# Reordering of the Vector engine's per-slot work in the attention pipeline: PV sums and reciprocal, probability split, and normalising multiply

A Trainium2 kernel in raw Bass, reviewed for correctness before it was run.

## The reference

~~~python
import numpy as np
import jax
import jax.numpy as jnp
def _softmax(x, axis=-1):
    return jax.nn.softmax(x, axis=axis)
def _gelu(x):
    return jax.nn.gelu(x, approximate=True)
def _silu(x):
    return jax.nn.silu(x)
def _sigmoid(x):
    return jax.nn.sigmoid(x)
def _layernorm(x, axis=-1, eps=1e-05):
    m = jnp.mean(x, axis=axis, keepdims=True)
    v = jnp.var(x, axis=axis, keepdims=True)
    return (x - m) / jnp.sqrt(v + eps)
def _scatter_add(tgt, idx, src, axis=0):
    return tgt.at[idx].add(src)
def _segment_sum(src, seg, n):
    return jax.ops.segment_sum(src, seg, n)
kernel_name = 'mk_flamingo_gated_d1_seqx_r8_0a4924'
def setup_inputs(seed: int=0):
    np.random.seed(seed)
    _w = jnp.asarray
    def _rec_inputs():
        import jax
        import jax.numpy as jnp
        _rk = jax.random.key(seed)
        x = 7.22e-05 + 1 * jax.random.normal(jax.random.fold_in(_rk, 1), (8, 128, 256), jnp.float32)
        _lenS = 128 - jax.random.randint(jax.random.fold_in(_rk, 7), (8,), 0, max(1, 128 // 4) + 1, jnp.int32)
        _lenS2 = 128 - jax.random.randint(jax.random.fold_in(_rk, 8), (8,), 0, max(1, 128 // 4) + 1, jnp.int32)
        _ctx_512P = jax.random.normal(jax.random.fold_in(_rk, 11), (8, 16, 64), jnp.float32)
        _ctx_512c = jax.random.dirichlet(jax.random.fold_in(_rk, 511), 0.3 * jnp.ones((16,), jnp.float32), (8, 128))
        _ctx_512t = jnp.einsum('bsk,bkd->bsd', _ctx_512c, _ctx_512P)
        _ctx_512t = _ctx_512t * jax.lax.rsqrt(jnp.mean(jnp.square(_ctx_512t)) + 1e-12) * 0.953939
        ctx_512 = -0.000514642 + 1.00011 * (_ctx_512t + 0.3 * jax.random.normal(jax.random.fold_in(_rk, 611), (8, 128, 64), jnp.float32))
        _g = jax.random.normal(jax.random.fold_in(_rk, 9001), (2, 1), jnp.float32)
        _g = jnp.sign(_g) * jnp.maximum(jnp.abs(_g), 1.0) + (_g == 0) * 1.0
        g_xattn = _g[0]
        g_ffn = _g[1]
        return (x, ctx_512, g_xattn, g_ffn)
    x, ctx_512, g_xattn, g_ffn = _rec_inputs()
    def _L0_xattn_setup():
        import jax, jax.numpy as jnp
        import numpy as np
        B, S, H, NH, L = (2, 256, 256, 16, 64)
        HD = H // NH
        key = jax.random.key(seed)
        k1, k2, k3, k4, k5 = jax.random.split(key, 5)
        scale = 0.02
        return {'q': jax.random.normal(k1, (B, S, H), dtype=jnp.float32), 'latent_kv': jax.random.normal(k2, (B, S, L), dtype=jnp.float32), 'Wq': jax.random.normal(k3, (H, H), dtype=jnp.float32) * scale, 'Wkv_expand': jax.random.normal(k4, (2 * H, L), dtype=jnp.float32) * scale, 'Wout': jax.random.normal(k5, (H, H), dtype=jnp.float32) * scale}
    _L0_xattn_all = _L0_xattn_setup()
    _L0_xattn_in = {k: v for k, v in _L0_xattn_all.items() if k in ('Wq', 'Wkv_expand', 'Wout')}
    del _L0_xattn_all
    def _L0_ffn_setup():
        import jax, jax.numpy as jnp
        import numpy as np
        B, T, D = (4, 256, 256)
        E = 8
        K = 2
        F = 1024 // (E // 2)
        key = jax.random.key(seed)
        ks = jax.random.split(key, 5)
        s_in = 1.0 / np.sqrt(D)
        s_mid = 1.0 / np.sqrt(F)
        x = jax.random.normal(ks[0], (B, T, D), dtype=jnp.float32)
        Wr = jax.random.normal(ks[1], (D, E), dtype=jnp.float32) * s_in
        Wg = jax.random.normal(ks[2], (E, D, F), dtype=jnp.float32) * s_in
        Wu = jax.random.normal(ks[3], (E, D, F), dtype=jnp.float32) * s_in
        Wd = jax.random.normal(ks[4], (E, F, D), dtype=jnp.float32) * s_mid
        return {'x': x, 'Wr': Wr, 'Wg': Wg, 'Wu': Wu, 'Wd': Wd}
    _L0_ffn_all = _L0_ffn_setup()
    _L0_ffn_in = {k: v for k, v in _L0_ffn_all.items() if k in ('Wr', 'Wg', 'Wu', 'Wd')}
    del _L0_ffn_all
    return {'x': x, 'ctx_512': ctx_512, 'g_xattn': g_xattn, 'g_ffn': g_ffn, 'L0_xattn_Wq': _L0_xattn_in['Wq'], 'L0_xattn_Wkv_expand': _L0_xattn_in['Wkv_expand'], 'L0_xattn_Wout': _L0_xattn_in['Wout'], 'L0_ffn_Wr': _L0_ffn_in['Wr'], 'L0_ffn_Wg': _L0_ffn_in['Wg'], 'L0_ffn_Wu': _L0_ffn_in['Wu'], 'L0_ffn_Wd': _L0_ffn_in['Wd']}
def reference(x, ctx_512, g_xattn, g_ffn, L0_xattn_Wq, L0_xattn_Wkv_expand, L0_xattn_Wout, L0_ffn_Wr, L0_ffn_Wg, L0_ffn_Wu, L0_ffn_Wd):
    import jax
    import jax.numpy as jnp
    def _L0_xattn_ref(q, latent_kv, Wq, Wkv_expand, Wout):
        import jax, jax.numpy as jnp
        import numpy as np
        B, S, H, NH, L = (2, 256, 256, 16, 64)
        HD = H // NH
        b, sq, _ = q.shape
        sk = latent_kv.shape[1]
        qp = q @ Wq.T
        kv = latent_kv @ Wkv_expand.T
        k, v = jnp.split(kv, 2, axis=-1)
        qh = qp.reshape(b, sq, NH, HD).transpose(0, 2, 1, 3)
        kh = k.reshape(b, sk, NH, HD).transpose(0, 2, 1, 3)
        vh = v.reshape(b, sk, NH, HD).transpose(0, 2, 1, 3)
        inv_sqrt_d = 1.0 / jnp.sqrt(jnp.float32(HD))
        scores = jnp.einsum('bhqd,bhkd->bhqk', qh, kh) * inv_sqrt_d
        causal = jnp.tril(jnp.ones((sq, sk), dtype=bool))
        scores = jnp.where(causal, scores, jnp.finfo(scores.dtype).min)
        attn = jax.nn.softmax(scores, axis=-1)
        out = jnp.einsum('bhqk,bhkd->bhqd', attn, vh)
        out = out.transpose(0, 2, 1, 3).reshape(b, sq, H)
        return out @ Wout.T
    def _L0_ffn_ref(x, Wr, Wg, Wu, Wd):
        import jax, jax.numpy as jnp
        import numpy as np
        B, T, D = (4, 256, 256)
        E = 8
        K = 2
        F = 1024 // (E // 2)
        probs = jax.nn.softmax(x @ Wr, axis=-1)
        topk_w, topk_idx = jax.lax.top_k(probs, K)
        topk_w = topk_w / jnp.sum(topk_w, axis=-1, keepdims=True)
        output = jnp.zeros_like(x)
        for i in range(E):
            sel = topk_idx == i
            w_i = jnp.sum(topk_w * sel.astype(x.dtype), axis=-1, keepdims=True)
            h = jax.nn.silu(x @ Wg[i]) * (x @ Wu[i])
            e_out = h @ Wd[i]
            output = output + w_i * e_out
        return output
    x = x + jnp.tanh(g_xattn[0]) * _L0_xattn_ref(_layernorm(x, axis=-1), ctx_512, L0_xattn_Wq, L0_xattn_Wkv_expand, L0_xattn_Wout)
    x = x + jnp.tanh(g_ffn[0]) * _L0_ffn_ref(_layernorm(x, axis=-1), L0_ffn_Wr, L0_ffn_Wg, L0_ffn_Wu, L0_ffn_Wd)
    return x
_drawn_inputs = setup_inputs
def setup_inputs(seed=0):
    import zlib
    import numpy as np
    out = dict(_drawn_inputs(seed))
    spreads = {}
    factors = {'L0_xattn_Wq': 39.376}
    for name, (base, spread) in spreads.items():
        noise = np.random.default_rng([zlib.crc32(name.encode()), seed]).standard_normal(out[name].shape)
        drawn = base * np.exp(spread * noise) if base else spread * noise
        out[name] = jnp.asarray(drawn.astype(out[name].dtype))
    for name, factor in factors.items():
        out[name] = (out[name] * factor).astype(out[name].dtype)
    return out
~~~

## The kernel before

This version passed the check below.

Parts that the change does not touch are left out, as marked.

~~~python
from contextlib import ExitStack
import concourse.bass as bass
from concourse import mybir
ALU = mybir.AluOpType
ACT = mybir.ActivationFunctionType
AX_X = mybir.AxisListType.X
F32 = mybir.dt.float32
F32R = mybir.dt.float32r
BF16 = mybir.dt.bfloat16
F16 = mybir.dt.float16
U32 = mybir.dt.uint32
P = 128
MASKED = -3.0e38
EPS = 1e-5
def build_gated_block(nc, x, ctxT, g_attn, g_ffn, WqT, WkvT, WoT, Wr, Wgu, Wd, consts, consts16, out):
    NTOK, D = x.shape
    L = ctxT.shape[0]
    NB = NTOK // P
    KC = D // P
    HD = 16
    NH = D // HD
    HPC = P // HD
    E, _, F2 = Wgu.shape
    GH = 4
    GPB = NH // GH
    NG = NB * GPB
    SLOTS = 2 * GPB
    VW = 3 * HD + 2
    BANK = 512
    WPE = KC * F2 + KC * D
    PIECE = 512
    PIECES = WPE // PIECE
    TOPK = 2
    NTILES = TOPK * NB + E - 1
    ROUNDS = (NTILES + 1) // SLOTS
    QSCALE = HD ** -0.5
    PSCALE = 4096.0
    ROUND = 1.5 * 2.0 ** 23
    assert L * 2 == P and D == KC * P and F2 == 2 * D and NB == 8 and E == 8 and (NTILES + 1) % SLOTS == 0
    with ExitStack() as ctx:
        def sb(name, shape, dt=F32):
            return ctx.enter_context(nc.sbuf_tensor(name, shape, dt))
        def sem(name):
            return ctx.enter_context(nc.semaphore(name))
        ps = ctx.enter_context(nc.psum_tensor("ps", [P, 8, BANK], F32))
# ... lines 46 to 51 left out
        W = sb("W", [P, E, 2, WPE], F32R)
# ... lines 53 to 83 left out
        J = NTILES + 1
        tile_expert = sb("tile_expert", [P, J], U32)
        idx = sb("idx", [P, 2, J], U32)
        xnd = nc.dram_tensor("xnd", (NTOK, D), F32, kind="Internal").ap()
        yout = nc.dram_tensor("yout", (TOPK * NTOK + NTILES * P, D), F32, kind="Internal").ap()
# ... lines 89 to 103 left out
        NQ = 4 * NTOK
# ... lines 105 to 141 left out
        NA = TOPK * NB * P
# ... lines 143 to 189 left out
        ROUTER_SLOT = NG + 2
        QUARTER = NTOK // 4
        FILL_P0, FILL_TAIL, FILL_MOE = 12, 12, 10
        TAIL = X2T_OUT_LAG - GPB + 1
        PREFETCHES = 16 * (HPC + 1)
        def due(i, s, lag, step=1, last=NG):
            n = s - lag
            if n % step:
                return False
            return not isinstance(i, int) or 0 <= SLOTS * i + n < last
        def last_lag(lag, i, s):
            early = isinstance(i, int) and i > 0 and s >= (4 if lag == X2T_LAG else 3)
            return lag - 1 if early else lag
# ... lines 203 to 207 left out
        X_LAG, GU_LAG, H_LAG, Y_LAG, SEND_LAG = 0, 1, 2, 3, 7
        def tile_due(i, s, lag):
            return not isinstance(i, int) or 1 <= SLOTS * i + s - lag <= NTILES
        def tile_past(i, s, lag, back):
            return not isinstance(i, int) or SLOTS * i + s - lag > back
        HALF = NTOK // 2
        JOBS = []
# ... lines 215 to 223 left out
        def _(sp):
# ... lines 225 to 240 left out
            def prefetch(u, b):
                for j in range(HPC):
                    rows = slice(HD * j, HD * j + HD)
                    sp.dma_start(f(kbd[rows, u, :, j, :]), f(kT[rows, :, bass.ts(b, P)])).then_inc(kq_loaded[u], 16)
                sp.dma_start(f(qb[:, u, :, :]), f(qT[:, :, bass.ts(b, P)])).then_inc(kq_loaded[u], 16)
# ... lines 246 to 261 left out
            def feed(i):
                if not isinstance(i, int) or i > 1:
                    store(2 * i - 4, 0)
                sp.wait_ge(scores_done, SLOTS * i - GPB)
                prefetch(0, 2 * i)
                if not isinstance(i, int) or i > 1:
                    sp.wait_ge(w_split, PIECES * (2 * i - 3))
                load_expert(2 * i - 2, 0)
                if not isinstance(i, int) or i > 1:
                    store(2 * i - 3, 1)
                sp.wait_ge(scores_done, SLOTS * i)
                prefetch(1, 2 * i + 1)
                if not isinstance(i, int) or i > 1:
                    sp.wait_ge(w_split, PIECES * (2 * i - 2))
                load_expert(2 * i - 1, 1)
# ... lines 277 to 288 left out
            for q in range(2):
                part = slice(q * NB // 2, (q + 1) * NB // 2)
                for k in range(TOPK):
                    sp.dma_start(yk[:, k, part, :], yout_v[k, :, part, :]).then_inc(yk_in[k][q], 16)
            for t in range(NB):
                q, n = t // (NB // 2), t % (NB // 2)
# ... lines 295 to 301 left out
        def _(pool):
# ... lines 303 to 318 left out
            nc.gpsimd.tensor_tensor(wq[:, 1], rawq, f(wq[:, 0]), ALU.subtract).then_inc(wq_split, 1)
            nc.gpsimd.memset(vx[:, :, :, 3 * HD:VW], 1.0).then_inc(ones_set, 1)
            nc.gpsimd.memset(f(kbd[:, 1, :, :, :]), 0.0).then_inc(kbd_zeroed, 1)
            for pair in range(NB // 2):
# ... lines 323 to 325 left out
                pool.wait_ge(v2_done, pair + 1)
                r = vres[:, pair % 2, :].rearrange("p (g d) -> p g d", d=HD)
                v = vx[:, 2 * pair:2 * pair + 2, :, :].rearrange("p b h w -> p (b h) w")
                nc.gpsimd.tensor_tensor(v[:, :, 2 * HD:3 * HD], r, v[:, :, HD:2 * HD],
                                        ALU.subtract).then_inc(v3_done, 1)
            pool.wait_ge(wr_hi, 1)
            nc.gpsimd.tensor_tensor(wr[:, 1], wrr[:, :, :], f(wr[:, 0]), ALU.subtract).then_inc(wr_split, 1)
            def split_piece(e, n, slot, count):
                part = slice(PIECE * n, PIECE * n + PIECE)
                src = stage[:, slot, part]
                hi = W[:, bass.ds(e, 1), 0, part].rearrange("p e w -> p (e w)")
                lo = W[:, bass.ds(e, 1), 1, part].rearrange("p e w -> p (e w)")
                nc.gpsimd.tensor_tensor(hi, src, one[:, :].to_broadcast([P, PIECE]), ALU.mult).then_inc(w_hi, 1)
                pool.wait_ge(w_hi, count)
                nc.gpsimd.tensor_tensor(lo, src, f(hi), ALU.subtract).then_inc(w_split, 1)
            PIECE_SLOTS = {2: (0,), 3: (1,), 4: (2,), 6: (3,), 7: (4, 5)}
            def body(i, slots):
                for s in slots:
                    if due(i, s, last_lag(POW_LAG, i, s), GPB):
                        n = (s - last_lag(POW_LAG, i, s)) // GPB
                        u = n % 2
                        b = 2 * i + n
                        pool.wait_ge(squares2, b + 1)
                        nc.gpsimd.tensor_tensor(mv2[:, u, 1:2], mv2[:, u, 1:2], d_eps, ALU.add).then_inc(eps2, 1)
                        pool.wait_ge(eps2, b + 1)
                        nc.gpsimd.tensor_tensor(mv2[:, u, 1:2], mv2[:, u, 1:2], mhalf[:, 0, :], ALU.pow).then_inc(rsum2, 1)
# ... lines 352 to 391 left out
            for q in range(2):
                t = (q + 1) * NB // 2 - 1
                pool.wait_ge(add0_done, t + 1)
                pool.wait_ge(weighted, q + 1)
                nc.gpsimd.tensor_tensor(xs[:, t, :], xs[:, t, :], ys[:, t, :], ALU.add).then_inc(last_done, 1)
        @block.scalar
        def _(act):
# ... lines 399 to 405 left out
            def second_part(pair):
                act.wait_ge(job_lo, job("v", pair))
                v = vx[:, 2 * pair:2 * pair + 2, :, :].rearrange("p b h w -> p (b h) w")
                nc.scalar.copy(v[:, :, HD:2 * HD], vres[:, pair % 2, :].rearrange("p (g d) -> p g d", d=HD)
                               ).then_inc(v2_done, 1)
            for n, (kind, a, hf) in enumerate(JOBS):
                bank = ps[:, n % 8, :]
                act.wait_ge(job_done, n + 1)
                if kind == "k":
                    op = nc.scalar.copy(kT[:, a, bass.ts(hf, HALF)], bank)
                elif kind == "q":
                    op = nc.scalar.activation(qT[:, a, bass.ts(hf, HALF)], bank, ACT.Copy, scale=QSCALE)
                elif kind == "t":
                    op = nc.scalar.copy(xT[:, 0, :, bass.ts(a, 2 * P)], bank.rearrange("p (c t) -> p c t", c=KC))
                else:
                    v = vx[:, 2 * a:2 * a + 2, :, :].rearrange("p b h w -> p (b h) w")
                    op = nc.scalar.copy(v[:, :, 0:HD], bank.rearrange("p (g d) -> p g d", d=HD))
                op.then_inc(job_hi, 1)
                for pair in range(NB // 2):
# ... lines 425 to 432 left out
            def body(i, slots):
                for s in slots:
                    if due(i, s, EVICT_LAG):
                        n = s - EVICT_LAG
                        act.wait_ge(turned, SLOTS * i + n + 1)
                        if not isinstance(i, int) or SLOTS * i + n >= 2:
                            act.wait_ge(pv_done, SLOTS * i + n - 1)
                        nc.scalar.activation(pth[:, n % 2, :], ps[:, 2 + n % 2, :], ACT.Copy,
                                             scale=PSCALE).then_inc(pth_done, 1)
                    if due(i, s, last_lag(SQUARES_LAG, i, s), GPB):
                        n = (s - last_lag(SQUARES_LAG, i, s)) // GPB
                        act.wait_ge(mean2, 2 * i + n + 1)
                        nc.scalar.activation(junk[:, :], nrm[:, 2 + n % 2, :], ACT.Square, bias=nm2[:, n % 2, :],
                                             accum_out=mv2[:, n % 2, 1:2]).then_inc(squares2, 1)
                    if due(i, s, last_lag(ATT_LO_LAG, i, s), GPB):
                        n = (s - last_lag(ATT_LO_LAG, i, s)) // GPB
                        act.wait_ge(attT_done, 2 * i + n + 1)
                        if not isinstance(i, int) or 2 * i + n >= 1:
                            act.wait_ge(oproj_done, 2 * i + n)
                        nc.scalar.copy(rT[:, 0, 0], ps[:, 6, 0:KC * P].rearrange("p (c t) -> p c t", c=KC)
                                       ).then_inc(attT_hi, 1)
                    if due(i, s, 0):
                        act.wait_ge(negm_done, SLOTS * i + s + 1)
                        if not isinstance(i, int) or i > 0 or s >= 2:
                            act.wait_ge(turned, SLOTS * i + s - 1)
                        else:
# ... lines 459 to 463 left out
                        op.then_inc(exp_done, 1)
                    if due(i, s, last_lag(X2T_OUT_LAG, i, s), GPB):
                        n = (s - last_lag(X2T_OUT_LAG, i, s)) // GPB
                        act.wait_ge(x2T_done, 2 * i + n + 2)
# ... lines 468 to 517 left out
        def _(dve):
            nc.vector.memset(f(kbd[:, 0, :, :, :]), 0.0).then_inc(kbd_zeroed, 1)
            def statistics(half):
# ... lines 521 to 528 left out
                t = bass.ts(half, NB // 2)
                nc.vector.tensor_scalar(mv[:, t, 1:2], mv[:, t, 1:2], EPS, None, ALU.add).then_inc(eps1, 1)
            def normalise(half):
                dve.wait_ge(rstd1, half + 1)
# ... lines 533 to 541 left out
            statistics(1)
            def job_low(n):
                kind, a, hf = JOBS[n]
                bank = ps[:, n % 8, :]
                dve.wait_ge(job_hi, n + 1)
                if kind == "k":
                    half = bass.ts(hf, HALF)
                    op = nc.vector.tensor_tensor(kT[:, KC + a, half], bank, f(kT[:, a, half]), ALU.subtract)
                elif kind == "q":
                    half = bass.ts(hf, HALF)
                    op = nc.vector.scalar_tensor_tensor(qT[:, KC + a, half], bank, QSCALE, f(qT[:, a, half]),
                                                        ALU.mult, ALU.subtract)
                elif kind == "t":
                    op = nc.vector.tensor_tensor(xT[:, 1, :, bass.ts(a, 2 * P)], bank.rearrange("p (c t) -> p c t", c=KC),
                                                 f(xT[:, 0, :, bass.ts(a, 2 * P)]), ALU.subtract)
                else:
                    if a >= 2:
                        dve.wait_ge(v3_done, a - 1)
                    v = vx[:, 2 * a:2 * a + 2, :, :].rearrange("p b h w -> p (b h) w")
                    op = nc.vector.tensor_tensor(vres[:, a % 2, :].rearrange("p (g d) -> p g d", d=HD),
                                                 bank.rearrange("p (g d) -> p g d", d=HD), v[:, :, 0:HD], ALU.subtract)
                op.then_inc(job_lo, 1)
            for n in range(len(JOBS)):
                if n == job("q", 0, 0) - 1:
                    normalise(1)
                job_low(n)
            def normalise2(i, s):
                if due(i, s, last_lag(NORM2_LAG, i, s), GPB):
                    n = (s - last_lag(NORM2_LAG, i, s)) // GPB
                    b, u = 2 * i + n, n % 2
                    dve.wait_ge(rstd2_done, b + 1)
                    if not isinstance(i, int) or b >= 2:
                        dve.wait_ge(x2T_done, b + 1)
                    nc.vector.tensor_scalar(nrm[:, u, :], nrm[:, 2 + u, :], nm2[:, u, :], rstd2[:, u, :],
                                            ALU.add, ALU.mult).then_inc(norm2, 1)
            def body(i, slots):
                for s in slots:
                    if due(i, s, 0):
                        dve.wait_ge(scores_done, SLOTS * i + s + 1)
                        if not isinstance(i, int) or i > 0 or s >= 2:
                            dve.wait_ge(exp_done, SLOTS * i + s - 1)
                        nc.vector.tensor_reduce(negm[:, s % 2, :], ps[:, s % 2, :].rearrange("p (h k) -> p h k", h=GH),
                                                AX_X, ALU.max, negate=True).then_inc(negm_done, 1)
                    if not isinstance(i, int):
                        normalise2(i, s)
                    if due(i, s, EVICT_LAG):
                        n = s - EVICT_LAG
                        dve.wait_ge(pth_done, SLOTS * i + n + 1)
                        if not isinstance(i, int) or SLOTS * i + n >= 2:
                            dve.wait_ge(pv_done, SLOTS * i + n - 1)
                        nc.vector.scalar_tensor_tensor(ptl[:, n % 2, :], ps[:, 2 + n % 2, :], PSCALE,
                                                       pth[:, n % 2, :], ALU.mult, ALU.subtract).then_inc(ptl_done, 1)
                    for part, lag in ((0, HALF0_LAG), (1, HALF1_LAG)):
                        if due(i, s, lag, GPB):
                            n = (s - lag) // GPB
                            half = 2 * (2 * i + n) + part
                            bank = ps[:, 4 + part, :].rearrange("p (h w) -> p h w", w=64)
                            o = slice(P * part, P * part + P)
                            dve.wait_ge(pv_done, GPB * (2 * i + n) + 2 * part + 2)
                            nc.vector.tensor_reduce(attr[:, o].rearrange("p (h d) -> p h d", d=HD),
                                                    bank[:, :, 0:3 * HD].rearrange("p h (c d) -> p h d c", c=3),
                                                    AX_X, ALU.add).then_inc(sums_done, 1)
                            nc.vector.reciprocal(rinv[:, :].unsqueeze(2),
                                                 bank[:, :, 3 * HD:3 * HD + 1]).then_inc(sums_done, 1)
                            dve.wait_ge(sums_done, 2 * half + 2)
                            if not isinstance(i, int) or 2 * i + n >= 1:
                                dve.wait_ge(attT_done, 2 * i + n)
                            nc.vector.tensor_tensor(att[:, o].rearrange("p (h d) -> p h d", d=HD),
                                                    attr[:, o].rearrange("p (h d) -> p h d", d=HD),
                                                    rinv[:, :].unsqueeze(2).to_broadcast([P, HPC, HD]),
                                                    ALU.mult).then_inc(att_done, 1)
                    if isinstance(i, int):
                        normalise2(i, s)
                    if due(i, s, last_lag(ATT_LO_LAG, i, s), GPB):
                        n = (s - last_lag(ATT_LO_LAG, i, s)) // GPB
                        dve.wait_ge(attT_hi, 2 * i + n + 1)
                        if not isinstance(i, int) or 2 * i + n >= 1:
                            dve.wait_ge(oproj_done, 2 * i + n)
                        nc.vector.tensor_tensor(rT[:, 0, 1], ps[:, 6, 0:KC * P].rearrange("p (c t) -> p c t", c=KC),
                                                f(rT[:, 0, 0]), ALU.subtract).then_inc(attT_lo, 1)
                    if due(i, s, last_lag(X1_LAG, i, s), GPB):
                        n = (s - last_lag(X1_LAG, i, s)) // GPB
                        b, u = 2 * i + n, n % 2
                        xb = xs[:, bass.ds(b, 1), :].rearrange("p b d -> p (b d)")
                        dve.wait_ge(oproj_done, b + 1)
                        if isinstance(i, int) and 2 * i + n == 0:
                            dve.wait_ge(tg_set, 1)
                        if not isinstance(i, int) or b >= 2:
                            dve.wait_ge(xn_stored[u], 32 + 32 * (i + n // 2))
                        nc.vector.scalar_tensor_tensor(nrm[:, 2 + u, :], ps[:, 7, 0:D], tg[:, 0:1], xb, ALU.mult, ALU.add,
                                                       accum_out=mv2[:, u, 0:1]).then_inc(x1_done, 1)
                        dve.wait_ge(x1_done, b + 1)
                        nc.vector.tensor_scalar(nm2[:, u, :], mv2[:, u, 0:1], -1.0 / D, None, ALU.mult).then_inc(mean2, 1)
                    if due(i, s, last_lag(X2T_OUT_LAG, i, s), GPB):
                        n = (s - last_lag(X2T_OUT_LAG, i, s)) // GPB
                        b = 2 * i + n
                        dve.wait_ge(x2T_hi, b + 1)
                        nc.vector.tensor_tensor(xT[:, 1, :, bass.ts(b, P)],
                                                ps[:, 6, 0:KC * P].rearrange("p (c t) -> p c t", c=KC),
                                                f(xT[:, 0, :, bass.ts(b, P)]), ALU.subtract).then_inc(x2T_lo, 1)
            schedule(dve, body, NB // 2, TAIL)
            steps = [0]
            def step(ins, running=0):
                steps[0] += 1
                ins.then_inc(rt_step, 1)
                dve.wait_ge(rt_step, steps[0] - running)
            def over_e(ap):
                return ap.unsqueeze(2).to_broadcast([P, NB, E])
            dve.wait_ge(rt_T, 1)
            logits = ps[:, 2, 0:NB * E].rearrange("p (t e) -> p t e", e=E)
            step(nc.vector.tensor_reduce(lmax[:, :], logits, AX_X, ALU.max))
            nc.vector.tensor_tensor(lg[:, :, :], logits, over_e(lmax[:, :]), ALU.subtract).then_inc(rt_exp_in, 1)
            dve.wait_ge(rt_exp, 1)
            step(nc.vector.tensor_reduce(psum_r[:, :], pr[:, :, :], AX_X, ALU.add))
            step(nc.vector.reciprocal(wk[:, 0], psum_r[:, :]))
            step(nc.vector.tensor_tensor(pr[:, :, :], pr[:, :, :], over_e(wk[:, 0]), ALU.mult))
            for k in range(TOPK):
                if k > 0:
                    step(nc.vector.scalar_tensor_tensor(pr[:, :, :], choice[:, 0], -4.0, pr[:, :, :], ALU.mult, ALU.add))
                    step(nc.vector.tensor_reduce(wk[:, k], pr[:, :, :], AX_X, ALU.max))
                step(nc.vector.tensor_tensor(order[:, :, :], pr[:, :, :], over_e(wk[:, k]), ALU.is_equal))
                step(nc.vector.tensor_tensor(order[:, :, :], order[:, :, :], falling.unsqueeze(1).to_broadcast([P, NB, E]),
                                             ALU.mult))
                step(nc.vector.tensor_reduce(lmax[:, :], order[:, :, :], AX_X, ALU.max))
                step(nc.vector.tensor_tensor(choice[:, k], order[:, :, :], over_e(lmax[:, :]), ALU.is_equal))
            nc.vector.tensor_tensor(chosen[:, :, :], choice[:, 0], choice[:, 1], ALU.add).then_inc(chosen_set, 1)
            step(nc.vector.tensor_tensor(psum_r[:, :], wk[:, 0], wk[:, 1], ALU.add))
            step(nc.vector.reciprocal(psum_r[:, :], psum_r[:, :]))
            step(nc.vector.tensor_scalar(psum_r[:, :], psum_r[:, :], tg[:, 1:2], None, ALU.mult))
            step(nc.vector.tensor_tensor(wk, wk, psum_r[:, :].unsqueeze(1).to_broadcast([P, TOPK, NB]), ALU.mult))
            def over_k(ap):
                return ap.unsqueeze(1).to_broadcast([P, TOPK, NB, E])
            dve.wait_ge(counted, 1)
            count = ps[:, 3, NB * E:NB * E + E].unsqueeze(2).to_broadcast([P, E, NB])
            step(nc.vector.tensor_tensor(picked, choice, over_k(ps[:, 3, 0:NB * E].rearrange("p (t e) -> p t e", e=E)),
                                         ALU.mult), 1)
            step(nc.vector.tensor_tensor(full, count, fulls, ALU.is_gt), 1)
            step(nc.vector.tensor_reduce(rank_k.rearrange("p (k t) -> p k t", k=TOPK), picked, AX_X, ALU.add), 1)
            step(nc.vector.tensor_reduce(ntiles, full, AX_X, ALU.add), 1)
            step(nc.vector.tensor_scalar(over, rank_k, -(P - 1) / 2, 1.0 / P, ALU.add, ALU.mult), 1)
            step(nc.vector.tensor_tensor(cum, ntiles.unsqueeze(1).to_broadcast([P, E, E]), upto, ALU.mult), 1)
            step(nc.vector.tensor_scalar(over, over, ROUND, None, ALU.add), 1)
            step(nc.vector.tensor_reduce(cum_end, cum, AX_X, ALU.add), 1)
            step(nc.vector.tensor_scalar(nfull, over, -ROUND, None, ALU.add), 1)
            step(nc.vector.tensor_tensor(cum_start, cum_end, ntiles, ALU.subtract), 1)
            nc.vector.scalar_tensor_tensor(place, nfull, -float(P), rank_k, ALU.mult, ALU.add).then_inc(place_set, 1)
            dve.wait_ge(place_set, 1)
            nc.vector.tensor_tensor(at_place[:, 0:NB, :], place[:, 0:NB].unsqueeze(2).to_broadcast([P, NB, P]),
                                    col_no.unsqueeze(1).to_broadcast([P, NB, P]), ALU.is_equal
                                    ).then_inc(sorted_in, 1)
            dve.wait_ge(rt_step, steps[0])
            step(nc.vector.tensor_tensor(picked.rearrange("p k t e -> p (k t) e"), choice.rearrange("p k t e -> p (k t) e"),
                                         cum_start.unsqueeze(1).to_broadcast([P, TOPK * NB, E]), ALU.mult))
            step(nc.vector.tensor_reduce(tile_k.rearrange("p (k t) -> p k t", k=TOPK), picked, AX_X, ALU.add))
            step(nc.vector.tensor_tensor(tile_k, tile_k, nfull, ALU.add))
            step(nc.vector.tensor_tensor(in_tile, tile_k.unsqueeze(2).to_broadcast([P, TOPK * NB, J]),
                                         tile_no.unsqueeze(1).to_broadcast([P, TOPK * NB, J]), ALU.is_equal))
            nc.vector.tensor_scalar(at_tile[:, :, 0, :], in_tile, part_no, None, ALU.mult).then_inc(sorted_in, 1)
            nc.vector.tensor_tensor(at_tile[:, :, 1, :], in_tile, block_no.unsqueeze(2).to_broadcast([P, TOPK * NB, J]),
                                    ALU.mult).then_inc(sorted_in, 1)
            step(nc.vector.tensor_tensor(past, cum_end.unsqueeze(1).to_broadcast([P, J, E]),
                                         tile_no.unsqueeze(2).to_broadcast([P, J, E]), ALU.is_le))
            step(nc.vector.tensor_reduce(tile_e, past, AX_X, ALU.add))
            nc.vector.tensor_scalar(tile_expert[:, :], tile_e, float(E - 1), None, ALU.min).then_inc(experts_set, 1)
            dve.wait_ge(sorted_out, 1)
            part, blk = ps[:, 2, 0:J], ps[:, 2, J:2 * J]
            step(nc.vector.tensor_copy(v1, part))
            step(nc.vector.scalar_tensor_tensor(v1, blk, float(P), v1, ALU.mult, ALU.add))
            step(nc.vector.tensor_scalar(c0, v1, float(P + NTOK), -float(NTOK), ALU.is_ge, ALU.mult))
            step(nc.vector.scalar_tensor_tensor(c0, v1, -float(P), c0, ALU.add, ALU.add))
            nc.vector.tensor_scalar(idx[:, 0, :], c0, 0.0, None, ALU.max).then_inc(idx_set, 1)
            step(nc.vector.scalar_tensor_tensor(e0, v1, 0.0, empty_row, ALU.is_equal, ALU.mult))
            nc.vector.scalar_tensor_tensor(idx[:, 1, :], v1, -float(P), e0, ALU.add, ALU.add).then_inc(idx_set, 1)
            def moe(i, slots):
                for s in slots:
# ... lines 717 to 740 left out
            for q in range(2):
                half = range(q * NB // 2, (q + 1) * NB // 2)
                for k in range(TOPK):
                    dve.wait_ge(yk_in[k][q], 16)
                    for t in half[:len(half) - k]:
                        if k == 1:
                            dve.wait_ge(add0_done, t + 1)
                        nc.vector.scalar_tensor_tensor(xs[:, t, :], yk[:, k, t, :], wk[:, k, t:t + 1], xs[:, t, :],
                                                       ALU.mult, ALU.add).then_inc((add0_done, add1_done)[k], 1)
        @block.tensor
        def _(pe):
            def mm3(out_, a_hi, a_lo, b_hi, b_lo, first, last):
                nc.tensor.matmul(out_, a_hi, b_hi, start=first, stop=False)
                nc.tensor.matmul(out_, a_hi, b_lo, start=False, stop=False)
                return nc.tensor.matmul(out_, a_lo, b_hi, start=False, stop=last)
            def keep_clock_up(bank, products):
                for _ in range(products):
                    nc.tensor.matmul(bank, identb, cst16[:, 0:BANK], start=True, stop=True)
            for n, (kind, a, hf) in enumerate(JOBS):
                bank = ps[:, n % 8, :]
                half = bass.ts(hf, HALF)
                if n == 0:
# ... lines 763 to 767 left out
                if kind == "k":
                    w = wkv[:, a * P:(a + 1) * P]
                    nc.tensor.matmul(bank, w, cT[:, 0, half], start=True, stop=False)
                    mm = nc.tensor.matmul(bank, w, cT[:, 1, half], start=False, stop=True)
                elif kind == "v":
                    for u in range(2):
                        o = bank[:, D * u:D * u + D]
                        tok = bass.ts(2 * a + u, P)
                        nc.tensor.matmul(o, cT[:, 0, tok], wkv[:, D:2 * D], start=True, stop=False)
                        mm = nc.tensor.matmul(o, cT[:, 1, tok], wkv[:, D:2 * D], start=False, stop=True)
                elif kind == "t":
                    pe.wait_ge(in_const, 32)
                    pe.wait_ge(norm1, 2 * a + 2)
                    for u in range(2):
                        for c in range(KC):
                            mm = nc.tensor.transpose(bank[:, 2 * P * c + P * u:2 * P * c + P * u + P],
                                                     nrm[:, (2 * a + u) % 4, c * P:(c + 1) * P], identf)
                else:
                    pe.wait_ge(wq_split, 1)
                    if a == 0 and hf == 1:
                        keep_clock_up(bank, FILL_P0)
                    pe.wait_ge(job_lo, job("t", 2 * hf + 1))
                    for c in range(KC):
                        m = slice(a * P, (a + 1) * P)
                        mm = mm3(bank, wq[:, 0, c, m], wq[:, 1, c, m], xT[:, 0, c, half], xT[:, 1, c, half],
                                 c == 0, c == KC - 1)
                mm.then_inc(job_done, 1)
# ... lines 795 to 798 left out
            def body(i, slots):
                for s in slots:
                    if due(i, s, 0):
                        u, g = s // GPB, s % GPB
                        c, j0 = g // 2, GH * (g % 2)
                        if g == 0:
                            pe.wait_ge(kq_loaded[u], PREFETCHES * (i + 1))
                        if not isinstance(i, int) or i > 0 or s >= 2:
                            pe.wait_ge(exp_done, SLOTS * i + s - 1)
                        bank = ps[:, s % 2, :]
                        def keys(part):
                            return kbd[:, u, KC * part + c, j0:j0 + GH, :].rearrange("p h k -> p (h k)")
                        nc.tensor.matmul(bank.rearrange("p (h k) -> p h k", h=GH), identb,
                                         mask.unsqueeze(1).to_broadcast([P, GH, P]),
                                         start=True, stop=False)
                        mm3(bank, qb[:, u, c, :], qb[:, u, KC + c, :], keys(0), keys(1), False, True
                            ).then_inc(scores_done, 1)
                    if due(i, s, TURN_LAG):
                        n = s - TURN_LAG
                        pe.wait_ge(exp_done, SLOTS * i + n + 1)
                        if not isinstance(i, int) or SLOTS * i + n >= 2:
                            pe.wait_ge(ptl_done, SLOTS * i + n - 1)
                        for j in range(GH):
                            mm = nc.tensor.transpose(ps[:, 2 + n % 2, j * P:(j + 1) * P],
                                                     prob[:, n % 2, j * P:(j + 1) * P], identf)
                        mm.then_inc(turned, 1)
                    if due(i, s, PV_LAG):
                        n = s - PV_LAG
                        g = n % GPB
                        b = 2 * i + n // GPB
                        pe.wait_ge(ptl_done, SLOTS * i + n + 1)
                        if g % 2 == 0 and (not isinstance(i, int) or 2 * i + n // GPB >= 1):
                            pe.wait_ge(sums_done, 4 * (b - 1) + g + 2)
                        for j in range(GH):
                            hh = GH * (g % 2) + j
                            o = ps[:, 4 + g // 2, 64 * hh:64 * hh + 3 * HD + 1]
                            v = vx[:, bass.ds(b, 1), GH * g + j, 0:3 * HD + 1].rearrange("p b w -> p (b w)")
                            nc.tensor.matmul(o, pth[:, n % 2, j * P:(j + 1) * P], v, start=True, stop=False)
                            mm = nc.tensor.matmul(o, ptl[:, n % 2, j * P:(j + 1) * P], v, start=False, stop=True)
                        mm.then_inc(pv_done, 1)
                    if due(i, s, last_lag(ATT_T_LAG, i, s), GPB):
                        n = (s - last_lag(ATT_T_LAG, i, s)) // GPB
                        b = 2 * i + n
                        pe.wait_ge(att_done, 2 * b + 2)
                        if not isinstance(i, int) or b >= 1:
                            pe.wait_ge(x2T_lo, NB - 2 if isinstance(i, int) and b == NB - 1 else b)
                        for c in range(KC):
                            mm = nc.tensor.transpose(ps[:, 6, c * P:(c + 1) * P], att[:, c * P:(c + 1) * P], identf)
                        mm.then_inc(attT_done, 1)
                    if due(i, s, last_lag(OPROJ_LAG, i, s), GPB):
                        n = (s - last_lag(OPROJ_LAG, i, s)) // GPB
                        b = 2 * i + n
                        pe.wait_ge(attT_lo, b + 1)
                        if not isinstance(i, int) or b >= 1:
                            pe.wait_ge(x1_done, b)
                        for c in range(KC):
# ... lines 855 to 857 left out
                        if isinstance(i, int) and b == NB - 1:
                            keep_clock_up(ps[:, 3, :], FILL_TAIL)
                    if due(i, s, last_lag(X2T_LAG, i, s), GPB):
                        n = (s - last_lag(X2T_LAG, i, s)) // GPB
                        b, u = 2 * i + n, n % 2
# ... lines 863 to 902 left out
            M = TOPK * NB
# ... lines 904 to 911 left out
            def tile_experts(i, first, end):
                at = slice(SLOTS * i + first, SLOTS * i + end) if isinstance(i, int) else \
                    bass.ds(SLOTS * i + first, end - first)
                _, values = nc.values_load_multi_w_load_instructions(
# ... lines 916 to 918 left out
            def moe(i, slots):
# ... lines 920 to 923 left out
                for s in slots:
# ... lines 925 to 931 left out
                    if tile_due(i, s, GU_LAG):
# ... lines 933 to 937 left out
                        for c in range(KC):
                            def w(part):
                                return W[:, bass.ds(e, 1), part, c * F2:(c + 1) * F2].rearrange("p e w -> p (e w)")
                            tok = slice(n * P, n * P + P)
                            mm = mm3(ps[:, 2 + n, :], xT[:, 0, c, tok], xT[:, 1, c, tok], w(0), w(1), c == 0, c == KC - 1)
                        mm.then_inc(gu_done, 1)
# ... lines 944 to 951 left out
                    if tile_due(i, s, Y_LAG):
# ... lines 953 to 957 left out
                        for c in range(KC):
                            def w(part):
                                at = KC * F2 + c * D
                                return W[:, bass.ds(e, 1), part, at:at + D].rearrange("p e w -> p (e w)")
# ... lines 962 to 965 left out
def kernel(x, ctx_512, g_xattn, g_ffn, L0_xattn_Wq, L0_xattn_Wkv_expand, L0_xattn_Wout, L0_ffn_Wr, L0_ffn_Wg,
# ... lines 967 to 972 left out
    B, S, D = x.shape
# ... lines 974 to 985 left out
    T, E = B * S, L0_ffn_Wr.shape[1]
    NB, K = T // P, 2
    J = K * NB + E
# ... lines 989 to 1004 left out
    args = [nc.dram_tensor(n, a.shape, mybir.dt.from_np(a.dtype), kind="ExternalInput").ap() for n, a in arrays.items()]
    out = nc.dram_tensor("out", (B * S, D), mybir.dt.float32, kind="ExternalOutput").ap()
# ... lines 1007 to 1010 left out
~~~

## The change

In each attention slot the Vector engine reduces the three-part PV product and takes the reciprocal of the softmax sum before it forms the low half of the transposed probabilities. This frees PSUM banks 4 and 5 earlier for the next block's PV products. It also puts the `ptl` instruction between the reciprocal and the multiply that depends on it, so that the `sums_done` wait is covered by useful work. A wait on `att_done` keeps the single `rinv` buffer and the reused `attr` half safe across consecutive halves.

~~~diff
--- before.py
+++ after.py
@@ -583,8 +583,21 @@
                         nc.vector.tensor_reduce(negm[:, s % 2, :], ps[:, s % 2, :].rearrange("p (h k) -> p h k", h=GH),
                                                 AX_X, ALU.max, negate=True).then_inc(negm_done, 1)
                     if not isinstance(i, int):
                         normalise2(i, s)
+                    for part, lag in ((0, HALF0_LAG), (1, HALF1_LAG)):
+                        if due(i, s, lag, GPB):
+                            n = (s - lag) // GPB
+                            bank = ps[:, 4 + part, :].rearrange("p (h w) -> p h w", w=64)
+                            o = slice(P * part, P * part + P)
+                            if not isinstance(i, int) or 4 * i + 2 * n + part > 0:
+                                dve.wait_ge(att_done, 4 * i + 2 * n + part)
+                            dve.wait_ge(pv_done, GPB * (2 * i + n) + 2 * part + 2)
+                            nc.vector.tensor_reduce(attr[:, o].rearrange("p (h d) -> p h d", d=HD),
+                                                    bank[:, :, 0:3 * HD].rearrange("p h (c d) -> p h d c", c=3),
+                                                    AX_X, ALU.add).then_inc(sums_done, 1)
+                            nc.vector.reciprocal(rinv[:, :].unsqueeze(2),
+                                                 bank[:, :, 3 * HD:3 * HD + 1]).then_inc(sums_done, 1)
                     if due(i, s, EVICT_LAG):
                         n = s - EVICT_LAG
                         dve.wait_ge(pth_done, SLOTS * i + n + 1)
                         if not isinstance(i, int) or SLOTS * i + n >= 2:
@@ -594,16 +607,9 @@
                     for part, lag in ((0, HALF0_LAG), (1, HALF1_LAG)):
                         if due(i, s, lag, GPB):
                             n = (s - lag) // GPB
                             half = 2 * (2 * i + n) + part
-                            bank = ps[:, 4 + part, :].rearrange("p (h w) -> p h w", w=64)
                             o = slice(P * part, P * part + P)
-                            dve.wait_ge(pv_done, GPB * (2 * i + n) + 2 * part + 2)
-                            nc.vector.tensor_reduce(attr[:, o].rearrange("p (h d) -> p h d", d=HD),
-                                                    bank[:, :, 0:3 * HD].rearrange("p h (c d) -> p h d c", c=3),
-                                                    AX_X, ALU.add).then_inc(sums_done, 1)
-                            nc.vector.reciprocal(rinv[:, :].unsqueeze(2),
-                                                 bank[:, :, 3 * HD:3 * HD + 1]).then_inc(sums_done, 1)
                             dve.wait_ge(sums_done, 2 * half + 2)
                             if not isinstance(i, int) or 2 * i + n >= 1:
                                 dve.wait_ge(attT_done, 2 * i + n)
                             nc.vector.tensor_tensor(att[:, o].rearrange("p (h d) -> p h d", d=HD),
~~~

## The check

The check is the build for the chip, then a run in the instruction-level simulator with its race detector on. The run must end, and the outputs must be finite and agree with the reference within bounds. The ways it can end:

A. it passes
B. a data race: two accesses to the same memory (SBUF, PSUM or DRAM) that nothing orders, a PSUM bank conflict among them
C. a semaphore race: a wait that different increments can meet, or an increment or clear that is not ordered with a wait and can change what the wait sees
D. deadlock or hang: instructions wait on each other for ever, whether the build finds the cycle, the simulator stops, or the run times out
E. NaN or inf turns up in an output or on the way
F. wrong values: finite, but they differ from the reference by more than the check allows
G. a read of memory that was never written or still holds another tile's data, or an access out of bounds
H. the build refuses the kernel: no space, an operand or instruction that the hardware rules do not allow, or a check of the builder such as low-precision accumulation
I. the chip stops the program with an error

## The review, before the run

Only the order of the DVE stream changes. The reduce and reciprocal of half h = 4i+2n+part move ahead of the `ptl` instruction of the same slot, and the multiply stays behind it. The arithmetic, operands and shapes are the same as before.

**Deadlock, the main risk.** In slot s the DVE now blocks on `dve.wait_ge(pv_done, GPB * (2 * i + n) + 2 * part + 2)` before it issues `ptl` of group e = s - EVICT_LAG.
- For part 0 of block b, the wait needs PV of group 4b+1. PE issues that only after `pe.wait_ge(ptl_done, SLOTS * i + n + 1)`, that is, after `ptl` of group 4b+1.
- With s = 4b + HALF0_LAG, that `ptl` lies in an earlier slot exactly when HALF0_LAG >= EVICT_LAG + 2. At HALF0_LAG = EVICT_LAG + 1 the old order runs and the new one hangs on the first block.
- The other consumer of `ptl`(e) is the turn of group e+2. It stands ahead of PV(4b+1) on PE only if HALF0_LAG - EVICT_LAG <= PV_LAG - TURN_LAG - 1.
- Part 1 gives the same conditions two slots later, provided HALF1_LAG = HALF0_LAG + 2.

The lag constants are not shown, but other lines bound them. `last_lag` drops an operation that would normally fall on tail slot 3, or slot 4 for X2T. Block 7's transposes wait for only `NB - 2` evacuations. Together these fit ATT_T_LAG = 8 and X2T_LAG = 11.
- HALF1_LAG is then about 6 or 7 and HALF0_LAG about 4 or 5.
- EVICT_LAG of 1 or 2 fits the ACT order, where the eviction precedes `exp` of slot s. The margin is then at least 2.
- HALF0_LAG = EVICT_LAG + 1 would have made the old DVE stream stall on PE right after each second `ptl`, an unlikely choice in a pipeline this finely staged.
- With TURN_LAG = 1 and PV_LAG of 2 or 3, the turn condition would need a margin of at most 1, so it does not bite.

**The new self-wait.** `dve.wait_ge(att_done, 4 * i + 2 * n + part)` asks for exactly h increments, and there is one per multiply.
- h = 0 is skipped in the first trip, and h = 1 waits for 1.
- In the tail, i = 4, n = -1, part = 1 gives 15, with multiplies 0 to 14 all earlier in the stream.
- It would hang only if both parts fell in one slot, which means equal lags modulo 4. PV finishes the two halves two groups apart, so a difference of 2 is natural.

**`rinv` and `attr`.** Multiply h-1 reads `rinv` before reciprocal h overwrites it, and `att_done` >= h orders the two. `attr[:, o]` was last read by multiply h-2, which is also covered. Read-after-write is still held by `dve.wait_ge(sums_done, 2 * half + 2)`. The `ptl` instruction now in between touches only bank 2 + n%2, `pth` and `ptl`.

**PSUM banks 4 and 5.** PE writes them and DVE reads after `pv_done`. PE reuses a bank only after `pe.wait_ge(sums_done, 4 * (b - 1) + g + 2)`: 4(b-1)+2 for bank 4 and 4(b-1)+4 for bank 5. That counts both reads of each half. An earlier release cannot let PE in early.

**Lost transitive ordering.** `sums_done` no longer implies `ptl`(e). PE never relied on that, because PV waits on `ptl_done` explicitly and the turn waits on `ptl_done` for bank 2 + n%2. `pth` reuse goes through `pv_done`, which itself follows `ptl`.

**Semaphore counts.** `sums_done` still rises by 2 per half and `att_done` by 1, both from DVE alone in the same order. No wait can be met by a different increment.

**`att`.** The write still waits on `attT_done` for the previous block, at its old position relative to the later steps.

**Build.** `bank` and `half` are each defined in the loop that uses them. The run-time wait value is a linear form in `i`, like its neighbours. No memory is added.

**Numerics and uninitialised reads.** The operations and their inputs are the same, and each read stays behind its producer.

The place that deserves the least trust is the `pv_done` wait standing ahead of `ptl`, whose safety rests on the gap between HALF0_LAG and EVICT_LAG.

Chances: A 84%, B 3%, C 1%, D 9%, E 0.5%, F 1%, G 0.5%, H 1%, I 0%.

Forecast: A.

## The result

The version passed the check.

## An earlier try

An earlier version of this change failed with a data race:

~~~text
RaceCondition: Single-core race (core 0)
WRITE(rinv) without proper synchronization with prior op READ(rinv) which is DVE instruction #57, but this WRITE is only synchronized with DVE instructions through #56.
Prior Instruction I-1379 : DVE TensorTensor wait:S[sums_done]>=2 out=[dt.float32@att_set:[[256, 128], [1, 128]]] in=[dt.float32@attr_set:[[256, 128], [1, 128]], dt.float32@rinv_set:[[8, 128], [1, 8], [0, 16]]] op=AluOpType.mult  update:S[att_done]++1
Current Instruction I-1391 : DVE Reciprocal out=[dt.float32@rinv_set:[[8, 128], [1, 8]]] in=[dt.float32@ps_set+2608:[[4096, 128], [64, 8]]]  update:S[sums_done]++1
~~~

From that version to this one:

~~~diff
--- before.py
+++ after.py
@@ -583,18 +583,20 @@
                         nc.vector.tensor_reduce(negm[:, s % 2, :], ps[:, s % 2, :].rearrange("p (h k) -> p h k", h=GH),
                                                 AX_X, ALU.max, negate=True).then_inc(negm_done, 1)
                     if not isinstance(i, int):
                         normalise2(i, s)
                     for part, lag in ((0, HALF0_LAG), (1, HALF1_LAG)):
                         if due(i, s, lag, GPB):
                             n = (s - lag) // GPB
                             bank = ps[:, 4 + part, :].rearrange("p (h w) -> p h w", w=64)
                             o = slice(P * part, P * part + P)
+                            if not isinstance(i, int) or 4 * i + 2 * n + part > 0:
+                                dve.wait_ge(att_done, 4 * i + 2 * n + part)
                             dve.wait_ge(pv_done, GPB * (2 * i + n) + 2 * part + 2)
                             nc.vector.tensor_reduce(attr[:, o].rearrange("p (h d) -> p h d", d=HD),
                                                     bank[:, :, 0:3 * HD].rearrange("p h (c d) -> p h d c", c=3),
                                                     AX_X, ALU.add).then_inc(sums_done, 1)
                             nc.vector.reciprocal(rinv[:, :].unsqueeze(2),
                                                  bank[:, :, 3 * HD:3 * HD + 1]).then_inc(sums_done, 1)
                     if due(i, s, EVICT_LAG):
                         n = s - EVICT_LAG
                         dve.wait_ge(pth_done, SLOTS * i + n + 1)
~~~

## Which parts matter

Each of these was run through the same check:

- the change without its part at lines 587 to 587 (from `if due(i, s, EVICT_LAG):`) of the kernel before: deadlocked ("DeadlockException: Deadlock detected! / simulate(): machine quiescent with 9 timeline(s) still parked — deadlock: /   core 0 I-1376: parked on SemWait { wait: SyncWait { sync_type: semaphore, id: 141, ant_name: Some("sums_done"), wait_mode: sem_ge_imm, wait_value: Some(2), wait_reg: None }, receive_overhead_ns: 7 }")
- the change without its part at lines 598 to 605 (from `bank = ps[:, 4 + part, :].rearrange("p (h w) -> p h w", w=64)`) of the kernel before: failed with a data race ("RaceCondition: Single-core race (core 0) / WRITE(attr) without proper synchronization with prior op WRITE(attr) which is DVE instruction #54, but this WRITE is only synchronized with DVE instructions through #51. / Prior Instruction I-1373 : DVE TensorReduce wait:S[pv_done]>=2 out=[dt.float32@attr_set:[[256, 128], [1, 128]]] in=[dt.float32@ps_set+2048:[[4096, 128], [64, 8], [1, 16], [16, 3]]] op=AluOpType.add axis=AxisListType.X  update:S[sums_done]++1")

## Why

The change moves the reduce and reciprocal of each half ahead of the `ptl` instruction. The multiply that reads `rinv` stays behind it. No operand or formula changes, so the outcome depends on ordering.

**`rinv`, one buffer for all halves.** This was the riskiest place, and the earlier try decides it. That try differed only in lacking the `att_done` wait. It failed with a `WRITE(rinv)` not synchronised with a prior `READ(rinv)`.
- The reader is the multiply with `wait:S[sums_done]>=2`, which is half 0.
- The writer is a reciprocal reading `ps_set+2608`. That is 5 × 512 + 48, so bank 5 and part 1, which makes it half 1.
- Both run on DVE and the reader comes first in the stream. The detector still does not accept program order as synchronisation.

The passing version adds `dve.wait_ge(att_done, 4 * i + 2 * n + part)` ahead of the reduce. For half 1 of the first block the value is 1, which is the increment of exactly that multiply. In general half h waits for h increments, so multiply h-1 has finished before reciprocal h writes. A value one lower would ask half 1 for 0 and leave the same pair open (not run). A value one higher would make DVE wait for a multiply that stands behind the wait in its own stream (not run).

**What the move cost.** The kernel before had the same single `rinv` and no `att_done` wait here, and it passed. An indirect ordering therefore covered the pair, and the move lost it. A plausible path starts at the `pth_done` wait of `ptl`, which used to stand ahead of the reduce. `pth_done` is raised by ACT, which by then has passed the `negm_done` wait of an earlier `exp`, and `negm_done` is a DVE increment.

The message says the reciprocal was synchronised through #56 and the multiply is #57. The run with the old lines kept numbers the first reduce #54. Reciprocal, `ptl` and multiply then fit #55, #56 and #57. This suggests that the remaining wait reached back only to `ptl`, the instruction just before the multiply. The evidence does not fix which path was lost, because that depends on the lag values.

**`attr`.** Reduce h overwrites the half that multiply h-2 read, and `att_done` >= h covers that too. Within a half, `dve.wait_ge(sums_done, 2 * half + 2)` still orders the multiply after both producers.

**The `pv_done` wait ahead of `ptl`.** In code order the waiter is the reduce, and `ptl` of the same slot stands behind it. PE issues PV of a group only after that group's `ptl_done`. For part 0 the group needed is 4b+1, so its `ptl` must lie in an earlier slot, which means HALF0_LAG >= EVICT_LAG + 2. A smaller gap would hang (not run). The run ended, so the gap suffices.

**Banks 4 and 5.** PE reuses them after `pe.wait_ge(sums_done, 4 * (b - 1) + g + 2)`, which counts both DVE reads of each half. Those increments moved together with the reads.

**Both halves of the edit are needed.**
- With the inserted block left out, nothing increments `sums_done`. The tool shows a wait for `sums_done` >= 2 parked for ever, the value that the multiply of half 0 waits for.
- With the old lines kept as well, the second reduce rewrites `attr` with no wait that covers the first, and the detector reports `WRITE(attr)` against `WRITE(attr)`.

These two runs show that the block must exist exactly once. They do not test the `att_done` wait. Only the earlier try does.

## On a chip

The pass shows no hardware time, so whether the new order shortens the attention phase is open; nothing shown settles it. The Trainium skill's VectorE page reports stale same-engine read-after-write without a semaphore, which the `sums_done` wait guards here. It reports no measurement for the write-after-read on `rinv` that the earlier try left open.

## The review in hindsight

The forecast was right. The deciding step was the `rinv` paragraph: "Multiply h-1 reads `rinv` before reciprocal h overwrites it, and `att_done` >= h orders the two." The earlier try without that wait failed on exactly this pair. The count of the wait, h increments for half h with h = 0 skipped, was also sound, and so was the slot condition for the `pv_done` wait.

One real gap is in "Lost transitive ordering". It asked only what `sums_done` no longer implies, namely `ptl`(e). It did not ask what the reduce and reciprocal lost by no longer standing behind the waits of `ptl`. That is most likely the ordering the move cost, and the earlier try shows that the check does not pass without the new wait. The code gives a sign of it: the old version had one `rinv` and no direct wait between multiply h-1 and reciprocal h.

## What to carry to other kernels

When an instruction is moved earlier in one engine's stream, list the waits that it used to stand behind, because they may have been ordering its buffers without naming them. For each single buffer it writes, find the wait (direct or through other engines) or the explicit drain that still orders the write after the last reader, even when reader and writer are on the same engine, as on DVE here. Then check that any wait moved ahead of a producer does not, through another engine, need that same producer.
